# A change to a kernel

A Trainium2 kernel in raw Bass. Each change is traced through the code before it is run; then its result is given, and at the end why.

## The inputs

From the reference program:

~~~python
kernel_name = 'mk_gps_d1_gnn_r8_4f7cbd'
~~~

The reference program's inputs, by name, type and shape:

~~~text
x: float32 [6250, 256]
src: int32 [100000]
dst: int32 [100000]
edge_type_16: int32 [100000]
edge_weight1: float32 [100000, 1]
L0_gnn_weight: float32 [16, 256, 256]
L0_mix_Wqkv: float32 [256, 768]
L0_mix_Wproj: float32 [256, 256]
L0_mix_bproj: float32 [256]
L0_mix_ln_g: float32 [256]
L0_mix_ln_b: float32 [256]
L0_mix_Wg1: float32 [256, 64]
L0_mix_bg1: float32 [64]
L0_mix_Wg2: float32 [64, 256]
L0_mix_bg2: float32 [256]
L0_ffn_router_w: float32 [8, 256]
L0_ffn_w1: float32 [8, 256, 256]
L0_ffn_b1: float32 [8, 256]
L0_ffn_w2: float32 [8, 256, 256]
L0_ffn_b2: float32 [8, 256]
~~~

## The kernel

This version passes the check below. Parts that the changes do not touch are left out, as marked.

~~~python
from contextlib import ExitStack
import concourse.bass as bass
from concourse import mybir
ALU = mybir.AluOpType
ACT = mybir.ActivationFunctionType
AX = mybir.AxisListType
F32 = mybir.dt.float32
F32R = mybir.dt.float32r
I32 = mybir.dt.int32
U32 = mybir.dt.uint32
P = 128
EPS = 1e-5
HI, LO = 0, 1
PASSES = ((HI, HI), (LO, HI), (HI, LO))
class Tally:
    def __init__(self, sem):
        self.sem, self.n = sem, 0
    def inc(self, instruction):
        instruction.then_inc(self.sem, 1)
        self.n = self.n + 1
    def link(self, eng, instruction):
        self.inc(instruction)
        eng.wait_ge(self.sem, self.n)
def gps_layer(nc, x, src, dst, rel, norm, Wr, Wqkv, Wproj, bproj, ln_g, ln_b, Wg1, bg1, Wg2, bg2,
              router_w, w1, b1, w2, b2, out):
    N, C = x.shape
    E = src.shape[0]
    R = Wr.shape[0]
    X = router_w.shape[0]
    G = Wg1.shape[1]
    NT = -(-N // P)
    TAIL = N - (NT - 1) * P
    NP = NT // 2
    CC = C // P
    HEAD = C // 8
    NB = P // HEAD
    EPT = 16
    SUP = 4
    WIN = P
    STEP = 64
    SHIFT = 4
    TAIL_GROUPS = EPT // SUP + 1
    ER = 99
    EB = 8
    ET = ER * EB
    PAD_DST = -100000
    VW = P + 1
    KVW = C + CC * VW
    WC = 4
    AHEAD = 2 * X
    FAR = 1 << 19
    SLOTS = 7
    RING = 16
    assert N * EPT == E and NT == 2 * NP + 1 and NT % SLOTS == 0 and CC == 2
    assert -(-E // P) + SHIFT <= (8 * NP + TAIL_GROUPS) * SUP <= ET and 4 * EB * P == RING * C
    table = nc.dram_tensor("table", [NT * P * R, C], F32).ap()
    kv_d = nc.dram_tensor("kv_d", [NT, P, KVW], F32).ap()
    xt_d = nc.dram_tensor("xt_d", [NT, P, 2 * C], F32).ap()
    hg_d = nc.dram_tensor("hg_d", [NT, G, P], F32).ap()
    dsl_d = nc.dram_tensor("dsl_d", [P, ET], F32).ap()
    gnn_d = nc.dram_tensor("gnn_d", [NT * P, C], F32).ap()
    ctx = ExitStack()
    with ctx:
        def sb(name, shape, dt, where=ctx):
            return where.enter_context(nc.sbuf_tensor(name, shape, dt))
        def sem(name):
            return ctx.enter_context(nc.semaphore(name))
        xres = sb("xres", [P, NT, C], F32)
        wreg = sb("wreg", [P, 2, 4, CC, WC, C], F32R)
        raw = sb("raw", [P, 2, CC * WC * C], F32)
# ... lines 71 to 115 left out
        tt = sb("tt", [P, 2, CC, 2 * P], F32R, two)
# ... lines 117 to 120 left out
        bank = [ctx.enter_context(nc.psum_tensor(f"bank{b}", [P, 512], F32)) for b in range(8)]
# ... lines 122 to 137 left out
        lg = rs[:, 3088:3088 + 2 * X].rearrange("p (a e) -> p a e", a=2)
# ... lines 139 to 193 left out
        var2_ready = sem("var2_ready")
# ... lines 195 to 216 left out
        edge_add = sem("edge_add")
# ... lines 218 to 226 left out
        h_act = sem("h_act")
        h_hi = sem("h_hi")
        h_lo = sem("h_lo")
        y_mm = sem("y_mm")
        y_add = sem("y_add")
# ... lines 232 to 241 left out
        def halves(t):
            return t.bitcast(F32)
        def edge_window(q):
            first = (STEP * q - WIN // 2) % P
            return dbl[:, (P - first) % P:(P - first) % P + P]
        def window_parts(q):
            return [(0, 128, 0)] if q else [(64, 128, -1), (0, 64, 0)]
        def apart(eng):
            eng.sem_inc(waited[eng_names.index(eng.engine)], 1)
        def first_phase_over(eng):
            eng.wait_ge(gnn_mm, 8 * NT)
            eng.wait_ge(bias_in, NT)
            eng.wait_ge(kmax_up, NT)
            eng.wait_ge(hgt_cp, NT)
            eng.wait_ge(kv_cp, 2 * NT)
            for b, n in ((0, NP + 1), (1, NP)):
                eng.wait_ge(xt_st[b], 16 * n)
                eng.wait_ge(kv_st[b], 16 * n)
                eng.wait_ge(hg_st[b], 16 * n)
        def adds_before(i, u):
            return 6 * i + 3 * (u // 2) + 2 * (u % 2) - 1
        @block.sync
        def _(sp):
            sp.wait_ge(cleared, 1)
            for a, v in ((src_r, src), (rel_r, rel), (dst_r, dst), (norm_r, norm.rearrange("e a -> (e a)"))):
                a3 = a.rearrange("p (b e) -> p b e", b=EB)
                first = (ER - SHIFT) * P
                sp.dma_start(a3[SHIFT:ER, 0, :], v[0:first].rearrange("(p e) -> p e", e=P)).then_inc(edges_in, 16)
                mid = first + (EB - 2) * ER * P
                sp.dma_start(a3[:, 1:EB - 1, :], v[first:mid].rearrange("(b p e) -> p b e", p=ER, e=P)).then_inc(edges_in, 16)
# ... lines 272 to 310 left out
            def load_slots(i):
                for s in range(SLOTS):
                    if not isinstance(i, int) or i > 0:
                        sp.wait_ge(ctx_mm, SLOTS * (i - 1) + s + 1)
                    sp.dma_start(slot[:, s, :], kv_d[bass.ds(SLOTS * i + s, 1)].rearrange("a p f -> (a p) f")
                                 ).then_inc(kv_in[s], 16)
# ... lines 317 to 320 left out
            def load_pair(p, nt):
                if not isinstance(p, int) or p > 0:
                    sp.wait_ge(proj_mm, p)
                sp.dma_start(halves(xtp[:, 0:nt, :]), xt_d[bass.ds(2 * p, nt)].rearrange("a p f -> p a f")).then_inc(xtp_in, 16)
                sp.dma_start(hgp[:, 0:nt, :], hg_d[bass.ds(2 * p, nt)].rearrange("a p f -> p a f")).then_inc(xtp_in, 16)
            def store_pair(p, nt):
                sp.wait_ge(y_add, 2 * X * p + X * nt + AHEAD)
                if nt == 2:
                    sp.dma_start(out[0:NP * 2 * P].rearrange("(a p) c -> p a c", p=P)[:, bass.ds(2 * p, 2), :],
                                 xres[:, bass.ds(2 * p, 2), :]).then_inc(out_st, 16)
                else:
                    sp.dma_start(out[(NT - 1) * P:N, :], xres[0:TAIL, NT - 1, :]).then_inc(out_st, 16)
# ... lines 333 to 343 left out
        def _(pool):
# ... lines 345 to 363 left out
            def load_x(i):
                pool.dma_start(xres[:, bass.ds(2 * i, 2), :],
                               x[0:NP * 2 * P].rearrange("(a p) c -> p a c", p=P)[:, bass.ds(2 * i, 2), :]
                               ).then_inc(x_in, 16)
            def load_tail():
                pool.dma_start(xres[0:TAIL, NT - 1, :], x[(NT - 1) * P:N, :]).then_inc(x_in, 16)
# ... lines 370 to 448 left out
            def gathers(i, groups):
                for s in range(groups):
                    if s % 4 == 0:
                        for g in range(4):
                            if not isinstance(i, int) or i > 0:
                                pool.wait_ge(gath[g], 64 * (2 * i - 1 + s // 4))
                        n = min(4, groups - s) * SUP
                        pool.tensor_copy(idxcur[:, s * SUP:s * SUP + n],
                                         gidx[:, bass.ds((8 * i + s) * SUP, n)]).then_inc(idx_cur, 1)
                        pool.wait_ge(idx_cur, 2 * i + s // 4 + 1)
                    if s >= 4 or not isinstance(i, int) or i > 0:
                        pool.wait_ge(msg_lo, SUP * (8 * i + s - 3))
                        apart(pool)
                    for j in range(SUP):
                        pool.indirect_dma_start(
                            stg[:, (s % 4) * SUP + j, :], None, table,
                            bass.IndirectOffsetOnAxis(ap=idxcur[:, s * SUP + j:s * SUP + j + 1], axis=0),
                            bounds_check=NT * P * R - 1, oob_is_err=False).then_inc(gath[s % 4], 16)
                    if s == 0 and not (isinstance(i, int) and i < 2):
                        roots2(i - 2, 2)
            def roots2(p, nt):
                pool.wait_ge(var2_ready, 2 * p + nt)
                apart(pool)
                pc.link(pool, pool.tensor_scalar(ve[:, 0:nt], mv[:, 0:nt, 1], EPS, None, ALU.add))
                pool.tensor_tensor(rstd[:, 0:nt], ve[:, 0:nt], half[:, 0:nt], ALU.pow).then_inc(rstd2_ready, 1)
            gathers(0, 8)
            base = pc.n
            gathers(1, 8)
            with pool.Fori(2, NP) as i:
                pc.n = base + i - 2
                gathers(i, 8)
# ... lines 480 to 484 left out
        def _(act):
            chunks = [Wr[WC * n:WC * n + WC] for n in range(4)] + \
                     [w[WC * n:WC * n + WC] for w in (w1, w2) for n in range(2)]
            def load_chunk(n):
                for c in range(CC):
                    act.dma_start(raw[:, n % 2, :].rearrange("p (c r o) -> p c r o", c=CC, r=WC)[:, c],
                                  chunks[n].rearrange("r (c p) o -> p c r o", p=P)[:, c]).then_inc(raw_in[n % 2], 16)
            def split_hi(n):
                act.wait_ge(raw_in[n % 2], 32 * (n // 2 + 1))
                act.copy(wreg[:, HI, n % 4].rearrange("p c r o -> p (c r o)"), raw[:, n % 2, :]).then_inc(w_hi, 1)
# ... lines 495 to 515 left out
            def table_out(k, j):
                if j % 4 == 0:
                    if not isinstance(k, int) or k > 0:
                        act.wait_ge(tbl_st[j // 4], 16 * k)
                act.wait_ge(gnn_mm, 8 * k + j + 1)
                act.copy(stage[:, j // 4, (j % 4) * 512:(j % 4 + 1) * 512], bank[3 + j % 4][:]).then_inc(tbl_act, 1)
            def xt_high(k, i, b):
                act.wait_ge(xt_psum, k + 1)
                if not isinstance(i, int) or i > 0:
                    act.wait_ge(gnn_mm, 8 * k - 8)
                    act.wait_ge(xt_st[b], 16 * i)
                act.copy(xt[b][:, HI].rearrange("p c n -> p (c n)"), bank[0][:, 0:C]).then_inc(xt_hi, 1)
# ... lines 528 to 561 left out
            def exps(i):
                for s in range(SLOTS):
                    act.wait_ge(k_shift, SLOTS * i + s + 1)
                    act.activation(slot[:, s, 0:C], slot[:, s, 0:C], ACT.Exp).then_inc(k_exp, 1)
            with act.Fori(0, NT // SLOTS) as i:
                exps(i)
            act.wait_ge(setup_pe, 8)
            act.mul(wqc[:, HI].rearrange("p c n -> p (c n)"), bank[4][:], 0.5).then_inc(setup_act, 1)
            first_phase_over(act)
            def msgs(i, s, first):
                S = 8 * i + s
                act.wait_ge(gath[s % 4], 64 * (2 * i + s // 4 + 1))
                if s >= 2 or not first:
                    act.wait_ge(edge_mm, S - 1)
                for j in range(SUP):
                    act.activation(mh[:, (s % 2) * SUP + j, :], stg[:, (s % 4) * SUP + j, :], ACT.Copy,
                                   scale=nrm[:, bass.ds(SUP * S + j, 1)]).then_inc(msg_hi, 1)
            def cols2(t, n):
                return t.rearrange("p (c n) -> p c n", c=CC)[:, :, 0:n]
            def GATE(p, nt):
                act.wait_ge(gate_mm, p + 1)
                for c in range(CC):
                    act.activation(gate[:, c * 256:c * 256 + nt * P], bank[5][:, c * 256:c * 256 + nt * P], ACT.Tanh,
                                   bias=bg2h[:, c:c + 1], scale=0.5).then_inc(gate_act, 1)
                act.wait_ge(og_dve, p + 1)
                act.copy(og[:, HI, :, 0:nt * P], cols2(ogf, nt * P)).then_inc(og_hi, 1)
            def NORM(p, nt):
                act.wait_ge(shift_dve, 2 * p + 2)
                for a in range(nt):
                    xk = xres[:, bass.ds(2 * p + a, 1), :].rearrange("p a c -> p (a c)")
                    act.activation(tn[:, a, :], xk, ACT.Identity, bias=nmr[:, a:a + 1],
                                   scale=rstd[:, a:a + 1]).then_inc(tn_act, 1)
                for a in range(nt):
                    xk = xres[:, bass.ds(2 * p + a, 1), :].rearrange("p a c -> p (a c)")
                    act.activation(xk, xk, ACT.Identity, bias=nmr[:, a:a + 1],
                                   scale=rst1[:, a:a + 1]).then_inc(acc_act, 1)
            def TURN(p, nt):
                act.wait_ge(tt_mm, p + 1)
                act.copy(tt[:, HI, :, 0:nt * P], cols2(bank[5][:], nt * P)).then_inc(tt_hi, 1)
            def LOGIT(p, nt):
                act.wait_ge(gap_dve, p + 1)
                act.activation(th[:, 0:nt], dlt[:, 0:nt], ACT.Tanh, scale=0.5).then_inc(gap_act, 1)
            def COMBT(p, nt):
                act.wait_ge(ct_mm, p + 1)
                act.copy(ct[:, 0:nt * P], bank[5][0:X, 0:nt * P]).then_inc(ct_act, 1)
            def LAYER1(p, nt, e):
                T = X * p + e
                act.wait_ge(h_mm, T + 1)
                if e >= 2 or not isinstance(p, int) or p > 0:
                    act.wait_ge(h_lo, T - 1)
                for c in range(CC):
                    act.activation(hf[e % 2][:, c * 256:c * 256 + nt * P], bank[2 + e % 2][:, c * 256:c * 256 + nt * P],
                                   ACT.Gelu, bias=b1c[:, 2 * e + c:2 * e + c + 1]).then_inc(h_act, 1)
                act.wait_ge(h_act, 2 * T + 2)
                if e >= 2 or not isinstance(p, int) or p > 0:
                    act.wait_ge(y_mm, T - 1)
                act.copy(ht[e % 2][:, HI, :, 0:nt * P], cols2(hf[e % 2], nt * P)).then_inc(h_hi, 1)
            def slot_of(i, s, groups, p1, n1, p2, n2):
                if s == 0 and not isinstance(i, int):
                    act.activation(small[0:1, 120:121], small[0:1, 121:122], ACT.Gelu).then_inc(table_kept, 1)
                if s < groups:
                    msgs(i, s, isinstance(i, int) and i == 0)
                in_slot(s, p1, n1, p2, n2, GATE=GATE, NORM=NORM, TURN=TURN, LOGIT=LOGIT, COMBT=COMBT, LAYER1=LAYER1)
            run(act, slot_of, NP, TAIL_GROUPS)
        @block.vector
        def _(dve):
            ch = Tally(dve_chain)
            dve.sem_inc(y_add, AHEAD)
            dve.memset(src_r, 0)
            dve.memset(rel_r, 0)
            dve.memset(dst_r, PAD_DST)
            dve.memset(norm_r, 0.0).then_inc(cleared, 1)
# ... lines 634 to 686 left out
            def split_lo(n):
                dve.wait_ge(w_hi, n + 1)
                dve.tensor_tensor(wreg[:, LO, n % 4].rearrange("p c r o -> p (c r o)"), raw[:, n % 2, :],
                                  halves(wreg[:, HI, n % 4].rearrange("p c r o -> p (c r o)")),
                                  ALU.subtract).then_inc(w_lo, 1)
# ... lines 692 to 707 left out
            def table_out(k, j):
                if j % 4 == 1:
                    if not isinstance(k, int) or k > 0:
                        dve.wait_ge(tbl_st[j // 4], 16 * k)
                dve.wait_ge(gnn_mm, 8 * k + j + 1)
                dve.tensor_copy(stage[:, j // 4, (j % 4) * 512:(j % 4 + 1) * 512], bank[3 + j % 4][:]).then_inc(tbl_dve, 1)
            def xt_low(k, b):
                dve.wait_ge(xt_hi, k + 1)
                dve.tensor_tensor(xt[b][:, LO].rearrange("p c n -> p (c n)"), bank[0][:, 0:C],
                                  halves(xt[b][:, HI].rearrange("p c n -> p (c n)")), ALU.subtract).then_inc(xt_lo, 1)
# ... lines 718 to 757 left out
            def shifts(i):
                for s in range(SLOTS):
                    dve.wait_ge(kv_in[s], 16 * i + 16)
                    dve.tensor_tensor(slot[:, s, 0:C], slot[:, s, 0:C], kmb[:], ALU.subtract).then_inc(k_shift, 1)
# ... lines 762 to 805 left out
            with dve.Else():
                dve.sem_inc(dve_chain, 3 * ET)
            ch.n = ch.n + 3 * ET
            def msgs(i, s, first):
                S = 8 * i + s
                if s >= 2 or not first:
                    dve.wait_ge(edge_mm, S - 1)
                dve.tensor_tensor(sel[:, (s % 2) * SUP:(s % 2 + 1) * SUP, :],
                                  edge_window(s // 2 % 2).unsqueeze(1).to_broadcast([P, SUP, P]),
                                  dpr[:, bass.ds(SUP * S, SUP)].unsqueeze(2).to_broadcast([P, SUP, P]),
                                  ALU.is_equal).then_inc(sel_done, 1)
                for j in range(SUP):
                    m = (s % 2) * SUP + j
                    dve.wait_ge(msg_hi, SUP * S + j + 1)
                    dve.scalar_tensor_tensor(out=ml[:, m, :], in0=stg[:, (s % 4) * SUP + j, :],
                                             scalar=nrm[:, bass.ds(SUP * S + j, 1)], in1=halves(mh[:, m, :]),
                                             op0=ALU.mult, op1=ALU.subtract).then_inc(msg_lo, 1)
            def adds(i, u):
                dve.wait_ge(edge_mm, 8 * i + min(2 * u + 2, TAIL_GROUPS if isinstance(i, int) and i == NP else 8))
                if not (isinstance(i, int) and i == 0 and u == 0):
                    dve.wait_ge(edge_add, adds_before(i, u))
                for a, b, t in window_parts(u % 2):
                    if isinstance(i, int) and not 0 <= 2 * i + u // 2 + t < NT:
                        continue
                    xk = xres[a:b, bass.ds(2 * i + u // 2 + t, 1), :].rearrange("p a c -> p (a c)")
                    dve.tensor_tensor(xk, bank[u % 2][a:b, 0:C], xk, ALU.add).then_inc(edge_add, 1)
            def cols2(t, n):
                return t.rearrange("p (c n) -> p c n", c=CC)[:, :, 0:n]
            def GATE(p, nt):
                n = nt * P
                dve.wait_ge(gate_act, 2 * p + 2)
                dve.wait_ge(out_mm, p + 1)
                dve.scalar_tensor_tensor(out=cols2(ogf, n), in0=cols2(gate, n), scalar=1.0,
                                         in1=cols2(bank[4][:], n), op0=ALU.add, op1=ALU.mult).then_inc(og_dve, 1)
            def GATE_LOW(p, nt):
                dve.wait_ge(og_hi, p + 1)
                dve.tensor_tensor(og[:, LO, :, 0:nt * P], cols2(ogf, nt * P),
                                  halves(og[:, HI, :, 0:nt * P]), ALU.subtract).then_inc(og_lo, 1)
            def STATS(p, nt):
                xp = xres[:, bass.ds(2 * p, nt), :]
                dve.wait_ge(proj_mm, p + 1)
                ch.link(dve, dve.tensor_tensor(xp, bank[4][:].rearrange("p (a c) -> p a c", a=2)[:, 0:nt], xp, ALU.add))
                apart(dve)
                for a in range(nt):
                    ch.inc(dve.bn_stats(stats[:, a, :], xres[:, bass.ds(2 * p + a, 1), :].rearrange("p a c -> p (a c)")))
                dve.wait_ge(dve_chain, ch.n)
                apart(dve)
                for a in range(nt):
                    dve.bn_aggr(mv[:, a, :], stats[:, a, :]).then_inc(var2_ready, 1)
            def NORM(p, nt):
                dve.wait_ge(rstd2_ready, p + 1)
                dve.scalar_tensor_tensor(out=nmr[:, 0:nt], in0=mv[:, 0:nt, 0], scalar=-1.0, in1=rstd[:, 0:nt],
                                         op0=ALU.mult, op1=ALU.mult).then_inc(shift_dve, 1)
                dve.tensor_scalar(rst1[:, 0:nt], rstd[:, 0:nt], 1.0, None, ALU.add).then_inc(shift_dve, 1)
            def TURN_LOW(p, nt):
                dve.wait_ge(tt_hi, p + 1)
                dve.tensor_tensor(tt[:, LO, :, 0:nt * P], cols2(bank[5][:], nt * P),
                                  halves(tt[:, HI, :, 0:nt * P]), ALU.subtract).then_inc(tt_lo, 1)
            def LOGIT(p, nt):
                dve.wait_ge(logit_mm, p + 1)
                ch.link(dve, dve.tensor_copy(lg[:, 0:nt], bank[4][:, 0:nt * X].rearrange("p (a e) -> p a e", a=nt)))
                apart(dve)
                for a in range(nt):
                    ch.inc(dve.max(top[:, a, :], lg[:, a, :]))
                dve.wait_ge(dve_chain, ch.n)
                apart(dve)
                dve.tensor_tensor(dlt[:, 0:nt], top[:, 0:nt, 0], top[:, 0:nt, 1], ALU.subtract).then_inc(gap_dve, 1)
                for a in range(nt):
                    ch.inc(dve.max_index(smallu[:, a, :], top[:, a, :], lg[:, a, :]))
            def COMB(p, nt):
# ... lines 876 to 884 left out
                dve.wait_ge(dve_chain, ch.n)
                dve.wait_ge(y_add, 2 * X * p + AHEAD)
                dve.tensor_tensor(comb[:, 0:nt], cb2[:, 0:nt], lg[:, 0:nt], ALU.add).then_inc(comb_dve, 1)
            def BIAS2(p, nt):
                dve.wait_ge(b2_mm, p + 1)
                dve.wait_ge(acc_act, 2 * p + nt)
                xp = xres[:, bass.ds(2 * p, nt), :]
                dve.tensor_tensor(xp, bank[4][:].rearrange("p (a c) -> p a c", a=2)[:, 0:nt], xp,
                                  ALU.add).then_inc(b2_add, 1)
            def LOW(p, nt, e):
                n = nt * P
                dve.wait_ge(h_hi, X * p + e + 1)
                dve.tensor_tensor(ht[e % 2][:, LO, :, 0:n], cols2(hf[e % 2], n),
                                  halves(ht[e % 2][:, HI, :, 0:n]), ALU.subtract).then_inc(h_lo, 1)
            def ADD(p, nt, e):
                dve.wait_ge(y_mm, X * p + e + 1)
                if e == 0:
                    dve.wait_ge(b2_add, p + 1)
                else:
                    dve.wait_ge(y_add, 2 * X * p + nt * e + AHEAD)
                for a in range(nt):
                    xk = xres[:, bass.ds(2 * p + a, 1), :].rearrange("p a c -> p (a c)")
                    dve.scalar_tensor_tensor(out=xk, in0=bank[6 + e % 2][:, a * C:(a + 1) * C],
                                             scalar=comb[:, a, e:e + 1], in1=xk, op0=ALU.mult,
                                             op1=ALU.add).then_inc(y_add, 1)
            def slot_of(i, s, groups, p1, n1, p2, n2):
                if not isinstance(i, int) and s == 0:
                    ch.n = ch.base + CHAIN2 * (i - 2)
                if s < groups:
                    msgs(i, s, isinstance(i, int) and i == 0)
                if s == 0 and groups and not (isinstance(i, int) and i == 0):
                    adds(i - 1, 3)
                elif 0 < s <= groups and (s % 2 == 0 or s == groups):
                    adds(i, (s - 1) // 2)
                in_slot(s, p1, n1, p2, n2, GATE=GATE, GATE_LOW=GATE_LOW, STATS=STATS, NORM=NORM, TURN_LOW=TURN_LOW,
                        LOGIT=LOGIT, COMB=COMB, BIAS2=BIAS2, LOW=LOW, ADD=ADD)
            def before_loop():
                ch.base = ch.n
            def after_loop():
                ch.n = ch.base + CHAIN2 * (NP - 2)
            run(dve, slot_of, NP, TAIL_GROUPS, before_loop, after_loop)
        @block.tensor
        def _(pe):
# ... lines 928 to 951 left out
            def three(dst, stat, mov, k0=0, chunks=CC):
                n = 0
                for c in range(chunks):
                    for a, b in PASSES:
                        mm = pe.matmul(dst, stat(a, c), mov(b, c), start=(n == 0), stop=(n == 3 * chunks - 1))
                        n += 1
                return mm
            def turn(k, b):
                pe.wait_ge(xn_ready, k + 1)
                if not isinstance(k, int) or k > 0:
                    pe.wait_ge(xt_lo, k)
                for c in range(CC):
                    mm = pe.transpose(bank[0][:, c * P:(c + 1) * P], xn[b][:, c * P:(c + 1) * P], ident[:])
                mm.then_inc(xt_psum, 1)
            def relations(k, b, j):
                if j % 2 == 0:
                    if j >= 4 or not isinstance(k, int) or k > 0:
                        pe.wait_ge(tbl_act, 4 * k + j // 2 - 1)
                else:
                    if j >= 4 or not isinstance(k, int) or k > 0:
                        pe.wait_ge(tbl_dve, 4 * k + (j - 3) // 2)
                w = 2 * (j % 2)
                three(bank[3 + j % 4][:], lambda a, c: xt[b][:, a, c, :],
                      lambda h, c: wreg[:, h, j // 2, c, w:w + 2, :].rearrange("p r o -> p (r o)")).then_inc(gnn_mm, 1)
# ... lines 976 to 1010 left out
            def contexts(i, first, last):
                for s in range(SLOTS):
                    pe.wait_ge(k_exp, SLOTS * i + s + 1)
                    rows = TAIL if last and s == SLOTS - 1 else P
                    for c in range(CC):
                        mm = pe.matmul(bank[2 + c][:, 0:VW], slot[0:rows, s, c * P:(c + 1) * P],
                                       slot[0:rows, s, C + c * VW:C + (c + 1) * VW],
                                       start=(first and s == 0), stop=(last and s == SLOTS - 1))
                    mm.then_inc(ctx_mm, 1)
# ... lines 1020 to 1026 left out
                    mm = pe.matmul(bank[4][:, d * C + c * P:d * C + (c + 1) * P], wqt[:, c, d * P:(d + 1) * P],
                                   ctxbd[:, c, :], start=True, stop=True)
            mm.then_inc(setup_pe, 1)
            def edges(i, s, groups, first):
                S = 8 * i + s
                u = s // 2
                if s % 2 == 0 and (u >= 2 or not first):
                    pe.wait_ge(edge_add, adds_before(i, u - 1) if u else adds_before(i - 1, 3))
                pe.wait_ge(sel_done, S + 1)
                for j in range(SUP):
                    m = (s % 2) * SUP + j
                    pe.wait_ge(msg_lo, SUP * S + j + 1)
                    pe.matmul(bank[u % 2][:, 0:C], sel[:, m, :], mh[:, m, :], start=(s % 2 == 0 and j == 0), stop=False)
                    mm = pe.matmul(bank[u % 2][:, 0:C], sel[:, m, :], ml[:, m, :], start=False,
                                   stop=(j == SUP - 1 and (s % 2 == 1 or s == groups - 1)))
                mm.then_inc(edge_mm, 1)
            def OUT(p, nt):
                n = nt * P
                pe.wait_ge(xtp_in, 32 * p + 32)
                if not isinstance(p, int) or p > 0:
                    pe.wait_ge(b2_add, p)
                    pe.wait_ge(ct_act, p)
                for v in range(CC):
                    mm = three(bank[4][:, v * 256:v * 256 + n], lambda a, c: wqc[:, a, c, v * P:(v + 1) * P],
                               lambda h, c: xtp[:, 0:nt, h * C + c * P:h * C + (c + 1) * P])
                mm.then_inc(out_mm, 1)
                for v in range(CC):
                    mm = pe.matmul(bank[5][:, v * 256:v * 256 + n], wg2[:, v * P:(v + 1) * P],
                                   hgp[:, 0:nt, :].rearrange("p a n -> p (a n)"), start=True, stop=True)
                mm.then_inc(gate_mm, 1)
            def PROJ(p, nt):
                pe.wait_ge(og_lo, p + 1)
                for a in range(nt):
                    mm = three(bank[4][:, a * C:(a + 1) * C], lambda h, c: og[:, h, c, a * P:(a + 1) * P],
                               lambda h, c: wproj[:, h, c, :])
                mm.then_inc(proj_mm, 1)
            def TURN(p, nt):
                pe.wait_ge(tn_act, 2 * p + nt)
                for a in range(nt):
                    for c in range(CC):
                        mm = pe.transpose(bank[5][:, c * 256 + a * P:c * 256 + (a + 1) * P],
                                          tn[:, a, c * P:(c + 1) * P], ident[:])
                mm.then_inc(tt_mm, 1)
            def LOGIT(p, nt):
                pe.wait_ge(tt_lo, p + 1)
                for a in range(nt):
                    mm = three(bank[4][:, a * X:(a + 1) * X], lambda h, c: tt[:, h, c, a * P:(a + 1) * P],
                               lambda h, c: rwh[:, h, c, :])
                mm.then_inc(logit_mm, 1)
            def COMBT(p, nt):
                pe.wait_ge(comb_dve, p + 1)
                for a in range(nt):
                    mm = pe.transpose(bank[5][0:X, a * P:(a + 1) * P], comb[:, a, :], ident[:])
                mm.then_inc(ct_mm, 1)
            def BIAS2(p, nt):
                pe.wait_ge(ct_act, p + 1)
                pe.wait_ge(gap_dve, p + 1)
                for a in range(nt):
                    mm = pe.matmul(bank[4][:, a * C:(a + 1) * C], ct[:, a * P:(a + 1) * P], b2s[:],
                                   start=True, stop=True)
                mm.then_inc(b2_mm, 1)
            def LAYER1(p, nt, e):
                n = nt * P
                if e == 0:
                    pe.wait_ge(tt_lo, p + 1)
                if e >= 2 or not isinstance(p, int) or p > 0:
                    pe.wait_ge(h_act, 2 * (X * p + e) - 2)
                for v in range(CC):
                    mm = three(bank[2 + e % 2][:, v * 256:v * 256 + n],
                               lambda a, c: wreg[:, a, e // WC, c, e % WC, v * P:(v + 1) * P],
                               lambda h, c: tt[:, h, c, 0:n])
                mm.then_inc(h_mm, 1)
            def LAYER2(p, nt, e):
                pe.wait_ge(h_lo, X * p + e + 1)
                pe.wait_ge(y_add, 2 * X * p + (nt * (e - 1) if e else -2) + AHEAD)
                for a in range(nt):
                    mm = three(bank[6 + e % 2][:, a * C:(a + 1) * C], lambda h, c: ht[e % 2][:, h, c, a * P:(a + 1) * P],
                               lambda h, c: wreg[:, h, 2 + e // WC, c, e % WC, :])
                mm.then_inc(y_mm, 1)
            def slot_of(i, s, groups, p1, n1, p2, n2):
                in_slot(s, p1, n1, p2, n2, OUT=OUT, PROJ=PROJ, TURN=TURN, LOGIT=LOGIT, COMBT=COMBT, BIAS2=BIAS2,
                        LAYER1=LAYER1, LAYER2=LAYER2)
                if s < groups:
                    edges(i, s, groups, isinstance(i, int) and i == 0)
            pe.wait_ge(dve_chain, FLAG_READY)
            far = pe.value_load(flag[0:1, 0:1], min_val=0, max_val=NT * P * R)
            with pe.If(far > 0):
# ... lines 1114 to 1120 left out
EDGE_PREP = 13
WG1_READY = EDGE_PREP + 7
FLAG_READY = WG1_READY + 3
MIXW_READY = FLAG_READY + 3
CHAIN2 = 15
SLOTS_OF_PAIR = (
    ("-COMB", "-LAYER1 1", "-LOW 0", "-COMBT", "-LAYER2 0", "-LOW 1"),
    ("-LAYER1 2", "-BIAS2", "-LAYER2 1", "-ADD 0", "-LOW 2"),
    ("-LAYER1 3", "+OUT", "-LAYER2 2", "-ADD 1", "-LOW 3"),
    ("-LAYER1 4", "+GATE", "-LAYER2 3", "-ADD 2", "+GATE_LOW", "-LOW 4"),
    ("-LAYER1 5", "-LAYER2 4", "+PROJ", "-ADD 3", "-LOW 5"),
    ("-LAYER1 6", "+STATS", "-LAYER2 5", "-ADD 4", "+NORM", "-LOW 6"),
    ("-LAYER1 7", "+TURN", "-LAYER2 6", "-ADD 5", "+TURN_LOW", "-LOW 7"),
    ("-LAYER2 7", "-ADD 6", "+LOGIT", "+LAYER1 0", "-ADD 7"),
)
def in_slot(s, p1, n1, p2, n2, **steps):
    for entry in SLOTS_OF_PAIR[s]:
        name, *expert = entry[1:].split()
        p, nt = (p1, n1) if entry[0] == "+" else (p2, n2)
        if nt and name in steps:
            steps[name](p, nt, *map(int, expert))
def run(eng, slot_of, pairs, tail_groups, before_loop=None, after_loop=None):
    for s in range(8):
        slot_of(0, s, 8, None, 0, None, 0)
    for s in range(8):
        slot_of(1, s, 8, 0, 2, None, 0)
    if before_loop:
        before_loop()
    with eng.Fori(2, pairs) as i:
        for s in range(8):
            slot_of(i, s, 8, i - 1, 2, i - 2, 2)
    if after_loop:
        after_loop()
    for s in range(8):
        slot_of(pairs, s, tail_groups, pairs - 1, 2, pairs - 2, 2)
    for s in range(8):
        slot_of(pairs + 1, s, 0, pairs, 1, pairs - 1, 2)
    for s in range(8):
        slot_of(pairs + 2, s, 0, None, 0, pairs, 1)
_INS = ['x', 'src', 'dst', 'edge_type_16', 'edge_weight1', 'L0_gnn_weight', 'L0_mix_Wqkv', 'L0_mix_Wproj',
        'L0_mix_bproj', 'L0_mix_ln_g', 'L0_mix_ln_b', 'L0_mix_Wg1', 'L0_mix_bg1', 'L0_mix_Wg2', 'L0_mix_bg2',
        'L0_ffn_router_w', 'L0_ffn_w1', 'L0_ffn_b1', 'L0_ffn_w2', 'L0_ffn_b2']
def kernel(**inputs):
# ... lines 1164 to 1169 left out
    for name in _INS:
        a = _np.ascontiguousarray(inputs[name])
        arrays[f"in_{name}"] = a
        args.append(nc.dram_tensor(f"in_{name}", a.shape, _mybir.dt.from_np(a.dtype), kind="ExternalInput").ap())
    args.append(nc.dram_tensor("out_x", inputs["x"].shape, _mybir.dt.float32, kind="ExternalOutput").ap())
# ... lines 1175 to 1178 left out
~~~

## The check

Each version is built for the chip and then run in the instruction-level simulator with its race detector on. The run must end, and the outputs must be finite and agree with the reference within bounds. A version can fail by a data race, a semaphore race, a deadlock, NaN or inf, wrong values, a read of memory that it has not written, or a refusal by the build. The simulator fills memory that was never written with NaN and refuses most reads of bytes that still belong to an earlier tile.

## Change 1, to the kernel above

~~~diff
--- before.py
+++ after.py
@@ -48,6 +48,7 @@
     KVW = C + CC * VW
     WC = 4
     AHEAD = 2 * X
+    BEGUN = 1
     FAR = 1 << 19
     SLOTS = 7
     RING = 16
@@ -258,6 +259,7 @@
                 eng.wait_ge(xt_st[b], 16 * n)
                 eng.wait_ge(kv_st[b], 16 * n)
                 eng.wait_ge(hg_st[b], 16 * n)
+        ALL_ADDS = 3 * NT
         def adds_before(i, u):
             return 6 * i + 3 * (u // 2) + 2 * (u % 2) - 1
         @block.sync
@@ -459,21 +461,21 @@
                     if s >= 4 or not isinstance(i, int) or i > 0:
                         pool.wait_ge(msg_lo, SUP * (8 * i + s - 3))
                         apart(pool)
+                    if s == 7 and not (isinstance(i, int) and i < 1):
+                        roots2(i - 1, 2)
                     for j in range(SUP):
                         pool.indirect_dma_start(
                             stg[:, (s % 4) * SUP + j, :], None, table,
                             bass.IndirectOffsetOnAxis(ap=idxcur[:, s * SUP + j:s * SUP + j + 1], axis=0),
                             bounds_check=NT * P * R - 1, oob_is_err=False).then_inc(gath[s % 4], 16)
-                    if s == 0 and not (isinstance(i, int) and i < 2):
-                        roots2(i - 2, 2)
             def roots2(p, nt):
                 pool.wait_ge(var2_ready, 2 * p + nt)
                 apart(pool)
                 pc.link(pool, pool.tensor_scalar(ve[:, 0:nt], mv[:, 0:nt, 1], EPS, None, ALU.add))
                 pool.tensor_tensor(rstd[:, 0:nt], ve[:, 0:nt], half[:, 0:nt], ALU.pow).then_inc(rstd2_ready, 1)
             gathers(0, 8)
+            gathers(1, 8)
             base = pc.n
-            gathers(1, 8)
             with pool.Fori(2, NP) as i:
                 pc.n = base + i - 2
                 gathers(i, 8)
@@ -568,21 +570,24 @@
             act.wait_ge(setup_pe, 8)
             act.mul(wqc[:, HI].rearrange("p c n -> p (c n)"), bank[4][:], 0.5).then_inc(setup_act, 1)
             first_phase_over(act)
-            def msgs(i, s, first):
+            def MSGS(i, s, groups):
+                if s >= groups:
+                    return
                 S = 8 * i + s
                 act.wait_ge(gath[s % 4], 64 * (2 * i + s // 4 + 1))
-                if s >= 2 or not first:
+                if s >= 2 or not isinstance(i, int) or i > 0:
                     act.wait_ge(edge_mm, S - 1)
                 for j in range(SUP):
                     act.activation(mh[:, (s % 2) * SUP + j, :], stg[:, (s % 4) * SUP + j, :], ACT.Copy,
                                    scale=nrm[:, bass.ds(SUP * S + j, 1)]).then_inc(msg_hi, 1)
             def cols2(t, n):
                 return t.rearrange("p (c n) -> p c n", c=CC)[:, :, 0:n]
-            def GATE(p, nt):
+            def GATE_ACT(p, nt):
                 act.wait_ge(gate_mm, p + 1)
                 for c in range(CC):
                     act.activation(gate[:, c * 256:c * 256 + nt * P], bank[5][:, c * 256:c * 256 + nt * P], ACT.Tanh,
                                    bias=bg2h[:, c:c + 1], scale=0.5).then_inc(gate_act, 1)
+            def GATE_HI(p, nt):
                 act.wait_ge(og_dve, p + 1)
                 act.copy(og[:, HI, :, 0:nt * P], cols2(ogf, nt * P)).then_inc(og_hi, 1)
             def NORM(p, nt):
@@ -595,38 +600,40 @@
                     xk = xres[:, bass.ds(2 * p + a, 1), :].rearrange("p a c -> p (a c)")
                     act.activation(xk, xk, ACT.Identity, bias=nmr[:, a:a + 1],
                                    scale=rst1[:, a:a + 1]).then_inc(acc_act, 1)
-            def TURN(p, nt):
+            def TURN_HI(p, nt):
                 act.wait_ge(tt_mm, p + 1)
                 act.copy(tt[:, HI, :, 0:nt * P], cols2(bank[5][:], nt * P)).then_inc(tt_hi, 1)
-            def LOGIT(p, nt):
+            def WEIGHT(p, nt):
                 act.wait_ge(gap_dve, p + 1)
                 act.activation(th[:, 0:nt], dlt[:, 0:nt], ACT.Tanh, scale=0.5).then_inc(gap_act, 1)
-            def COMBT(p, nt):
+            def COMBT_ACT(p, nt):
                 act.wait_ge(ct_mm, p + 1)
                 act.copy(ct[:, 0:nt * P], bank[5][0:X, 0:nt * P]).then_inc(ct_act, 1)
             def LAYER1(p, nt, e):
                 T = X * p + e
                 act.wait_ge(h_mm, T + 1)
                 if e >= 2 or not isinstance(p, int) or p > 0:
-                    act.wait_ge(h_lo, T - 1)
+                    act.wait_ge(h_lo, T - 1 + BEGUN)
                 for c in range(CC):
                     act.activation(hf[e % 2][:, c * 256:c * 256 + nt * P], bank[2 + e % 2][:, c * 256:c * 256 + nt * P],
                                    ACT.Gelu, bias=b1c[:, 2 * e + c:2 * e + c + 1]).then_inc(h_act, 1)
-                act.wait_ge(h_act, 2 * T + 2)
+                act.wait_ge(h_act, 2 * T + 2 + 2 * BEGUN)
                 if e >= 2 or not isinstance(p, int) or p > 0:
-                    act.wait_ge(y_mm, T - 1)
+                    act.wait_ge(y_mm, T - 1 + BEGUN)
                 act.copy(ht[e % 2][:, HI, :, 0:nt * P], cols2(hf[e % 2], nt * P)).then_inc(h_hi, 1)
             def slot_of(i, s, groups, p1, n1, p2, n2):
                 if s == 0 and not isinstance(i, int):
                     act.activation(small[0:1, 120:121], small[0:1, 121:122], ACT.Gelu).then_inc(table_kept, 1)
-                if s < groups:
-                    msgs(i, s, isinstance(i, int) and i == 0)
-                in_slot(s, p1, n1, p2, n2, GATE=GATE, NORM=NORM, TURN=TURN, LOGIT=LOGIT, COMBT=COMBT, LAYER1=LAYER1)
+                in_slot(i, s, groups, p1, n1, p2, n2, MSGS=MSGS, GATE_ACT=GATE_ACT, GATE_HI=GATE_HI, NORM=NORM,
+                        TURN_HI=TURN_HI, WEIGHT=WEIGHT, COMBT_ACT=COMBT_ACT, LAYER1=LAYER1)
             run(act, slot_of, NP, TAIL_GROUPS)
         @block.vector
         def _(dve):
             ch = Tally(dve_chain)
             dve.sem_inc(y_add, AHEAD)
+            dve.sem_inc(h_lo, BEGUN)
+            dve.sem_inc(h_act, 2 * BEGUN)
+            dve.sem_inc(y_mm, BEGUN)
             dve.memset(src_r, 0)
             dve.memset(rel_r, 0)
             dve.memset(dst_r, PAD_DST)
@@ -806,9 +813,11 @@
             with dve.Else():
                 dve.sem_inc(dve_chain, 3 * ET)
             ch.n = ch.n + 3 * ET
-            def msgs(i, s, first):
+            def MSGS(i, s, groups):
+                if s >= groups:
+                    return
                 S = 8 * i + s
-                if s >= 2 or not first:
+                if s >= 2 or not isinstance(i, int) or i > 0:
                     dve.wait_ge(edge_mm, S - 1)
                 dve.tensor_tensor(sel[:, (s % 2) * SUP:(s % 2 + 1) * SUP, :],
                                   edge_window(s // 2 % 2).unsqueeze(1).to_broadcast([P, SUP, P]),
@@ -829,6 +838,14 @@
                         continue
                     xk = xres[a:b, bass.ds(2 * i + u // 2 + t, 1), :].rearrange("p a c -> p (a c)")
                     dve.tensor_tensor(xk, bank[u % 2][a:b, 0:C], xk, ALU.add).then_inc(edge_add, 1)
+            def WINDOW(i, s, groups):
+                if s == 0 and not (isinstance(i, int) and i == 0):
+                    adds(i - 1, 3)
+                elif 0 < s <= groups:
+                    adds(i, (s - 1) // 2)
+            def LAST_WINDOW(i, s, groups):
+                if groups == s:
+                    WINDOW(i, s, groups)
             def cols2(t, n):
                 return t.rearrange("p (c n) -> p c n", c=CC)[:, :, 0:n]
             def GATE(p, nt):
@@ -844,6 +861,7 @@
             def STATS(p, nt):
                 xp = xres[:, bass.ds(2 * p, nt), :]
                 dve.wait_ge(proj_mm, p + 1)
+                dve.wait_ge(edge_add, ALL_ADDS if isinstance(p, int) and p == NP else adds_before(p + 1, 1))
                 ch.link(dve, dve.tensor_tensor(xp, bank[4][:].rearrange("p (a c) -> p a c", a=2)[:, 0:nt], xp, ALU.add))
                 apart(dve)
                 for a in range(nt):
@@ -852,7 +870,7 @@
                 apart(dve)
                 for a in range(nt):
                     dve.bn_aggr(mv[:, a, :], stats[:, a, :]).then_inc(var2_ready, 1)
-            def NORM(p, nt):
+            def SHIFT(p, nt):
                 dve.wait_ge(rstd2_ready, p + 1)
                 dve.scalar_tensor_tensor(out=nmr[:, 0:nt], in0=mv[:, 0:nt, 0], scalar=-1.0, in1=rstd[:, 0:nt],
                                          op0=ALU.mult, op1=ALU.mult).then_inc(shift_dve, 1)
@@ -861,9 +879,9 @@
                 dve.wait_ge(tt_hi, p + 1)
                 dve.tensor_tensor(tt[:, LO, :, 0:nt * P], cols2(bank[5][:], nt * P),
                                   halves(tt[:, HI, :, 0:nt * P]), ALU.subtract).then_inc(tt_lo, 1)
-            def LOGIT(p, nt):
+            def TOP(p, nt):
                 dve.wait_ge(logit_mm, p + 1)
-                ch.link(dve, dve.tensor_copy(lg[:, 0:nt], bank[4][:, 0:nt * X].rearrange("p (a e) -> p a e", a=nt)))
+                ch.link(dve, dve.tensor_copy(lg[:, 0:nt], bank[5][:, 0:nt * X].rearrange("p (a e) -> p a e", a=nt)))
                 apart(dve)
                 for a in range(nt):
                     ch.inc(dve.max(top[:, a, :], lg[:, a, :]))
@@ -885,9 +903,9 @@
                 dve.wait_ge(dve_chain, ch.n)
                 dve.wait_ge(y_add, 2 * X * p + AHEAD)
                 dve.tensor_tensor(comb[:, 0:nt], cb2[:, 0:nt], lg[:, 0:nt], ALU.add).then_inc(comb_dve, 1)
-            def BIAS2(p, nt):
+            def BIAS2_ADD(p, nt):
                 dve.wait_ge(b2_mm, p + 1)
-                dve.wait_ge(acc_act, 2 * p + nt)
+                dve.wait_ge(y_add, 2 * X * p + nt * 6 + AHEAD)
                 xp = xres[:, bass.ds(2 * p, nt), :]
                 dve.tensor_tensor(xp, bank[4][:].rearrange("p (a c) -> p a c", a=2)[:, 0:nt], xp,
                                   ALU.add).then_inc(b2_add, 1)
@@ -897,8 +915,11 @@
                 dve.tensor_tensor(ht[e % 2][:, LO, :, 0:n], cols2(hf[e % 2], n),
                                   halves(ht[e % 2][:, HI, :, 0:n]), ALU.subtract).then_inc(h_lo, 1)
             def ADD(p, nt, e):
-                dve.wait_ge(y_mm, X * p + e + 1)
+                dve.wait_ge(y_mm, X * p + e + 1 + BEGUN)
                 if e == 0:
+                    dve.wait_ge(acc_act, 2 * p + nt)
+                    dve.wait_ge(comb_dve, p + 1)
+                elif e == 6:
                     dve.wait_ge(b2_add, p + 1)
                 else:
                     dve.wait_ge(y_add, 2 * X * p + nt * e + AHEAD)
@@ -910,14 +931,9 @@
             def slot_of(i, s, groups, p1, n1, p2, n2):
                 if not isinstance(i, int) and s == 0:
                     ch.n = ch.base + CHAIN2 * (i - 2)
-                if s < groups:
-                    msgs(i, s, isinstance(i, int) and i == 0)
-                if s == 0 and groups and not (isinstance(i, int) and i == 0):
-                    adds(i - 1, 3)
-                elif 0 < s <= groups and (s % 2 == 0 or s == groups):
-                    adds(i, (s - 1) // 2)
-                in_slot(s, p1, n1, p2, n2, GATE=GATE, GATE_LOW=GATE_LOW, STATS=STATS, NORM=NORM, TURN_LOW=TURN_LOW,
-                        LOGIT=LOGIT, COMB=COMB, BIAS2=BIAS2, LOW=LOW, ADD=ADD)
+                in_slot(i, s, groups, p1, n1, p2, n2, MSGS=MSGS, WINDOW=WINDOW, LAST_WINDOW=LAST_WINDOW, GATE=GATE,
+                        GATE_LOW=GATE_LOW, STATS=STATS, SHIFT=SHIFT, TURN_LOW=TURN_LOW, TOP=TOP, COMB=COMB,
+                        BIAS2_ADD=BIAS2_ADD, LOW=LOW, ADD=ADD)
             def before_loop():
                 ch.base = ch.n
             def after_loop():
@@ -1027,10 +1043,12 @@
                     mm = pe.matmul(bank[4][:, d * C + c * P:d * C + (c + 1) * P], wqt[:, c, d * P:(d + 1) * P],
                                    ctxbd[:, c, :], start=True, stop=True)
             mm.then_inc(setup_pe, 1)
-            def edges(i, s, groups, first):
+            def SUMS(i, s, groups):
+                if s >= groups:
+                    return
                 S = 8 * i + s
                 u = s // 2
-                if s % 2 == 0 and (u >= 2 or not first):
+                if s % 2 == 0 and (u >= 2 or not isinstance(i, int) or i > 0):
                     pe.wait_ge(edge_add, adds_before(i, u - 1) if u else adds_before(i - 1, 3))
                 pe.wait_ge(sel_done, S + 1)
                 for j in range(SUP):
@@ -1043,13 +1061,14 @@
             def OUT(p, nt):
                 n = nt * P
                 pe.wait_ge(xtp_in, 32 * p + 32)
-                if not isinstance(p, int) or p > 0:
-                    pe.wait_ge(b2_add, p)
-                    pe.wait_ge(ct_act, p)
                 for v in range(CC):
                     mm = three(bank[4][:, v * 256:v * 256 + n], lambda a, c: wqc[:, a, c, v * P:(v + 1) * P],
                                lambda h, c: xtp[:, 0:nt, h * C + c * P:h * C + (c + 1) * P])
                 mm.then_inc(out_mm, 1)
+            def GATES(p, nt):
+                n = nt * P
+                if not isinstance(p, int) or p > 0:
+                    pe.wait_ge(gap_dve, p)
                 for v in range(CC):
                     mm = pe.matmul(bank[5][:, v * 256:v * 256 + n], wg2[:, v * P:(v + 1) * P],
                                    hgp[:, 0:nt, :].rearrange("p a n -> p (a n)"), start=True, stop=True)
@@ -1070,7 +1089,7 @@
             def LOGIT(p, nt):
                 pe.wait_ge(tt_lo, p + 1)
                 for a in range(nt):
-                    mm = three(bank[4][:, a * X:(a + 1) * X], lambda h, c: tt[:, h, c, a * P:(a + 1) * P],
+                    mm = three(bank[5][:, a * X:(a + 1) * X], lambda h, c: tt[:, h, c, a * P:(a + 1) * P],
                                lambda h, c: rwh[:, h, c, :])
                 mm.then_inc(logit_mm, 1)
             def COMBT(p, nt):
@@ -1080,7 +1099,8 @@
                 mm.then_inc(ct_mm, 1)
             def BIAS2(p, nt):
                 pe.wait_ge(ct_act, p + 1)
-                pe.wait_ge(gap_dve, p + 1)
+                if not isinstance(p, int) or p < NP:
+                    pe.wait_ge(var2_ready, 2 * (p + 1) + (1 if isinstance(p, int) and p == NP - 1 else 2))
                 for a in range(nt):
                     mm = pe.matmul(bank[4][:, a * C:(a + 1) * C], ct[:, a * P:(a + 1) * P], b2s[:],
                                    start=True, stop=True)
@@ -1090,24 +1110,22 @@
                 if e == 0:
                     pe.wait_ge(tt_lo, p + 1)
                 if e >= 2 or not isinstance(p, int) or p > 0:
-                    pe.wait_ge(h_act, 2 * (X * p + e) - 2)
+                    pe.wait_ge(h_act, 2 * (X * p + e) - 2 + 2 * BEGUN)
                 for v in range(CC):
                     mm = three(bank[2 + e % 2][:, v * 256:v * 256 + n],
                                lambda a, c: wreg[:, a, e // WC, c, e % WC, v * P:(v + 1) * P],
                                lambda h, c: tt[:, h, c, 0:n])
                 mm.then_inc(h_mm, 1)
             def LAYER2(p, nt, e):
-                pe.wait_ge(h_lo, X * p + e + 1)
+                pe.wait_ge(h_lo, X * p + e + 1 + BEGUN)
                 pe.wait_ge(y_add, 2 * X * p + (nt * (e - 1) if e else -2) + AHEAD)
                 for a in range(nt):
                     mm = three(bank[6 + e % 2][:, a * C:(a + 1) * C], lambda h, c: ht[e % 2][:, h, c, a * P:(a + 1) * P],
                                lambda h, c: wreg[:, h, 2 + e // WC, c, e % WC, :])
                 mm.then_inc(y_mm, 1)
             def slot_of(i, s, groups, p1, n1, p2, n2):
-                in_slot(s, p1, n1, p2, n2, OUT=OUT, PROJ=PROJ, TURN=TURN, LOGIT=LOGIT, COMBT=COMBT, BIAS2=BIAS2,
-                        LAYER1=LAYER1, LAYER2=LAYER2)
-                if s < groups:
-                    edges(i, s, groups, isinstance(i, int) and i == 0)
+                in_slot(i, s, groups, p1, n1, p2, n2, SUMS=SUMS, OUT=OUT, GATES=GATES, PROJ=PROJ, TURN=TURN,
+                        LOGIT=LOGIT, COMBT=COMBT, BIAS2=BIAS2, LAYER1=LAYER1, LAYER2=LAYER2)
             pe.wait_ge(dve_chain, FLAG_READY)
             far = pe.value_load(flag[0:1, 0:1], min_val=0, max_val=NT * P * R)
             with pe.If(far > 0):
@@ -1124,21 +1142,28 @@
 MIXW_READY = FLAG_READY + 3
 CHAIN2 = 15
 SLOTS_OF_PAIR = (
-    ("-COMB", "-LAYER1 1", "-LOW 0", "-COMBT", "-LAYER2 0", "-LOW 1"),
-    ("-LAYER1 2", "-BIAS2", "-LAYER2 1", "-ADD 0", "-LOW 2"),
-    ("-LAYER1 3", "+OUT", "-LAYER2 2", "-ADD 1", "-LOW 3"),
-    ("-LAYER1 4", "+GATE", "-LAYER2 3", "-ADD 2", "+GATE_LOW", "-LOW 4"),
-    ("-LAYER1 5", "-LAYER2 4", "+PROJ", "-ADD 3", "-LOW 5"),
-    ("-LAYER1 6", "+STATS", "-LAYER2 5", "-ADD 4", "+NORM", "-LOW 6"),
-    ("-LAYER1 7", "+TURN", "-LAYER2 6", "-ADD 5", "+TURN_LOW", "-LOW 7"),
-    ("-LAYER2 7", "-ADD 6", "+LOGIT", "+LAYER1 0", "-ADD 7"),
+    ("-LOW 0", "*MSGS", "-LAYER1 1", "-TOP", "*WINDOW", "-LAYER2 0", "-LOW 1", "+OUT", "*SUMS"),
+    ("-WEIGHT", "-COMB", "-ADD 0", "*MSGS", "+GATES", "+GATE_ACT", "-LAYER1 2", "-LAYER2 1", "-LOW 2", "+GATE",
+     "*SUMS"),
+    ("-ADD 1", "+GATE_HI", "+GATE_LOW", "*MSGS", "*WINDOW", "-LAYER1 3", "-LAYER2 2", "-LOW 3", "+PROJ", "*SUMS"),
+    ("-ADD 2", "+STATS", "*MSGS", "-LAYER1 4", "-LAYER2 3", "-LOW 4", "-COMBT", "*SUMS"),
+    ("-ADD 3", "-COMBT_ACT", "*MSGS", "*WINDOW", "-LAYER1 5", "-LAYER2 4", "+SHIFT", "-LOW 5", "*SUMS"),
+    ("-ADD 4", "+NORM", "*MSGS", "*LAST_WINDOW", "-LAYER1 6", "-LAYER2 5", "-LOW 6", "-BIAS2", "*SUMS"),
+    ("-ADD 5", "-BIAS2_ADD", "*MSGS", "*WINDOW", "+TURN", "-LAYER1 7", "+TURN_HI", "-LAYER2 6", "-LOW 7", "*SUMS"),
+    ("+TURN_LOW", "-ADD 6", "*MSGS", "-LAYER2 7", "+LOGIT", "+LAYER1 0", "-ADD 7", "*SUMS"),
 )
-def in_slot(s, p1, n1, p2, n2, **steps):
+def in_slot(i, s, groups, p1, n1, p2, n2, **steps):
     for entry in SLOTS_OF_PAIR[s]:
         name, *expert = entry[1:].split()
-        p, nt = (p1, n1) if entry[0] == "+" else (p2, n2)
-        if nt and name in steps:
-            steps[name](p, nt, *map(int, expert))
+        if name not in steps:
+            continue
+        if entry[0] == "*":
+            if groups:
+                steps[name](i, s, groups)
+        else:
+            p, nt = (p1, n1) if entry[0] == "+" else (p2, n2)
+            if nt:
+                steps[name](p, nt, *map(int, expert))
 def run(eng, slot_of, pairs, tail_groups, before_loop=None, after_loop=None):
     for s in range(8):
         slot_of(0, s, 8, None, 0, None, 0)
~~~

### Trace

1. Hunks in order.
 - BEGUN = 1 and ALL_ADDS = 3*NT are new.
 - Pool: `roots2(i - 1, 2)` at s == 7 replaces `roots2(i - 2, 2)` at s == 0, and `base` moves (var2_ready, rstd2_ready, ve, rstd).
 - ACT: MSGS; GATE is split; TURN_HI, WEIGHT and COMBT_ACT are renames; h_lo, h_act and y_mm waits are offset.
 - DVE: three sem_inc; WINDOW and LAST_WINDOW; STATS waits on edge_add; TOP reads bank 5; BIAS2_ADD runs before ADD 6; ADD 0 has new waits.
 - PE: OUT loses b2_add and ct_act; GATES is split off (bank 5, gap_dve); LOGIT goes to bank 5; BIAS2 waits on var2_ready.
 - The slot table and in_slot are rewritten.

2. Pool roots. Before, gathers(2..NP-1) did pairs 0..NP-3 and gathers(NP) did NP-2. Now gathers(1) does pair 0, the loop does 1..NP-2, and gathers(NP, 5) never reaches s == 7. Is a pair lost or doubled? The old code needed NP-1 and NP after the printed loop; those calls sit in the left-out tail lines, which the diff leaves alone. The new code needs exactly the same two. `base` now includes the one link of gathers(1), so `base + i - 2` at i = 2 is the real count. After the loop base+NP-2 also holds. Counts agree.

3. Can Pool reach roots2 in time? At s = 7 it waits msg_lo >= 4*(8i+4), which is MSGS of slot 3, then var2_ready of pair i-1, from STATS in DVE slot 3. SHIFT on DVE is in slot 4, after MSGS 4, whose gather (s = 4) was issued earlier. No cycle there. Gathers 5 and 6 are also issued before the root. Gather 7 comes after it and is needed only in slot 7.

4. BEGUN. DVE adds 1 to h_lo, 2 to h_act and 1 to y_mm before `cleared`. Every wait on them gains the same amount: ACT `T - 1 + BEGUN`, `2 * T + 2 + 2 * BEGUN`; DVE ADD `+ 1 + BEGUN`; PE LAYER1 `- 2 + 2 * BEGUN`, LAYER2 `+ 1 + BEGUN`. Could the DVE increment and a PE or ACT increment swap roles? At T = 1, PE waits h_act >= 2 (symbolic p = 0), met by DVE's 2. At T = 2 it waits 4: 2 from DVE, 2 from LAYER1 0. DVE's increments precede the first-phase work on which ACT and PE already wait (k_shift, w_lo chains), so they are present before any of these waits. No unshifted wait on the three remains in the printed lines.

5. Edge windows. WINDOW runs at slots 0, 2, 4, 6: adds(i-1,3), adds(i,0), adds(i,1), adds(i,2). Tail groups = 5: slots 0, 2, 4, then LAST_WINDOW at s = 5 gives u = 4//2 = 2; slot 6 fails `0 < s <= groups`. Increments: i = 0 gives 1+1+2+1 = 5 = adds_before(1,0). The tail gives 2+1+1 = 4, total 6NP-1+4 = 6NP+3 = 3*NT. ALL_ADDS is reached. STATS(p) waits adds_before(p+1,1) = 6p+7, after adds(p+1,0) in slot 2; STATS is in slot 3, so it is reachable, and tiles 2p and 2p+1 are complete.

6. Chain count. CHAIN2 = 15: STATS 3, TOP 1+2+2 = 5, leaving 7 for COMB (partly left out). Stage 1 now has STATS(0) only, and `ch.base` is taken after it. Each loop trip holds TOP(p2), COMB(p2), STATS(p1), still 15. Stage NP follows from `ch.base + CHAIN2 * (NP - 2)`.

7. Bank 4, with OUT's b2_add wait gone. OUT(p1) runs in slot 0; the last reader is BIAS2_ADD(p1-2), slot 6 of the stage before. PE slot 0 first runs LAYER2 0 of pair p1-1, waiting y_add >= 16(p1-1) - 2 + AHEAD, so ADD 6 of pair p1-2 is complete. That ADD waited `b2_add, p + 1`. OUT is ordered. For p1 = 1 the reader is STATS(0), ordered by rstd2, SHIFT, tn_act and TURN. BIAS2(p2) in slot 5 overwrites PROJ(p1), read by STATS(p1): var2_ready >= 2(p2+1)+2, or 2NP+1 for p2 = NP-1, whose successor has one tile. For p2 = NP no wait is made, yet ct_act needs COMB(NP), which waits y_add 16NP and so BIAS2_ADD(NP-1).

8. Bank 5. LOGIT(p) waits tt_lo, after TURN_HI and TURN_LOW read it. TOP reads columns 0:nt*X; GATES(p+1) waits gap_dve >= p+1, behind that copy. COMBT(p2) in slot 3 overwrites gates of p1: PE's PROJ(p1) in slot 2 waited og_lo, hence og_hi, og_dve and gate_act. TURN(p1) in slot 6 overwrites what COMBT_ACT reads: BIAS2 in slot 5 waited ct_act. With no p2 (stage 1), PROJ's chain covers it. With no p1 (last stage), COMBT follows TOP through comb_dve. All closed.

9. tt has one buffer. TURN_HI(p1) writes it in slot 6 while LAYER1 7(p2) reads it. Does PE finish first? ACT runs LAYER1 7 before TURN_HI and waits h_mm for that matmul, so yes. The low half follows tt_hi.

10. rstd, nmr, rst1. Pool writes rstd(p) after var2_ready from STATS(p), slot 3. DVE ADD 0(p-1), slot 1, waited acc_act of NORM(p-1), the last ACT reader. nmr and rst1 are rewritten by SHIFT, slot 4, after the same wait. mv: Pool's read precedes rstd2_ready, which SHIFT waited.

11. xres and comb. ADD 0 waits acc_act and comb_dve. BIAS2_ADD waits y_add 16p + 6nt, after ADD 5 in the same slot. ADD 6 waits b2_add and ADD 7 waits 16p + 7nt. The six adds, bias and last two form one chain; the sum is unchanged apart from order. store_pair still waits for all X*nt additions. COMB rewrites comb only after y_add 16p; COMBT(p-1) lies before b2_mm and so before ADD 6(p-1).

12. Deadlock walk, middle trip.
 - Slot 0: DVE LOW 0 needs h_hi from slot 7; TOP needs logit_mm from slot 7; WINDOW needs SUMS 7.
 - Slot 1: COMB needs ACT WEIGHT, first in its slot; GATES needs gap_dve from slot 0; GATE needs gate_act, which ACT issues before LAYER1 2.
 - Slot 2: GATE_LOW needs GATE_HI, first but for nothing on ACT; PROJ needs og_lo.
 - Slot 3: STATS needs proj_mm. Slot 4: COMBT_ACT needs COMBT of slot 3.
 - Slot 5: NORM needs SHIFT; BIAS2 needs ct_act. Slot 6: BIAS2_ADD needs b2_mm; TURN needs tn_act.
 - Slot 7: LOGIT needs TURN_LOW, first on DVE; ADD 7 needs LAYER2 7, which needs only ADD 5.
 - SUMS always follows its MSGS on other engines, and MSGS waits only SUMS two slots back. No cycle appears.

13. OUT(0) and GATES(0) now start two slots earlier. Their set-up waits, wqc and the xtp loads, rest partly on lines left out (before the PE run); OUT's own `xtp_in` wait is kept, and hgp is covered by it because GATES follows OUT on PE. load_pair(p) waits proj_mm >= p, after GATES(p-1). gate, ogf and og are rewritten only behind out_mm or gate_mm of the next pair, which follow PROJ on PE.

14. Weighing. No failure was found. The riskiest new access is OUT's write of bank 4 with the b2_add wait removed; LAYER2's y_add wait together with ADD 6's b2_add wait closes it. The residue is the unseen COMB and Pool tail lines, and how the detector views increments to h_act and y_mm from two engines. The forecast is a pass.

Verdict before the run: it passes the check (chance of passing: 83 in 100).

### Result

The version passed the check.

## Why change 1 passed

A near version failed with a data race:

~~~text
RaceCondition: Single-core race (core 0)
READ(raw) without proper synchronization with prior op WRITE(raw) which is DVE instruction #723, but this READ is only synchronized with DVE instructions through #722.
Prior Instruction I-2981 : DVE TensorTensor wait:S[y_add]>=R[DVE_tmp_2978] out=[dt.float32@raw_set+3072:[[4096, 128], [1, 16]]] in=[dt.float32@raw_set+3136:[[4096, 128], [1, 16]], dt.float32@raw_set+3088:[[4096, 128], [1, 16]]] op=AluOpType.add  update:S[comb_dve]++1
[cut]
~~~

From that version to this one (the hunks that bear on the fault; 5 others are left out):

~~~diff
--- before.py
+++ after.py
@@ -912,7 +916,8 @@
                                   halves(ht[e % 2][:, HI, :, 0:n]), ALU.subtract).then_inc(h_lo, 1)
             def ADD(p, nt, e):
-                dve.wait_ge(y_mm, X * p + e + 1)
+                dve.wait_ge(y_mm, X * p + e + 1 + BEGUN)
                 if e == 0:
                     dve.wait_ge(acc_act, 2 * p + nt)
+                    dve.wait_ge(comb_dve, p + 1)
                 elif e == 6:
                     dve.wait_ge(b2_add, p + 1)
~~~

The weak place is `comb`. Before the change, ADD 0 waited `b2_add`, and behind it stood `b2_mm`, `ct_act`, `ct_mm` and finally `comb_dve`, so the long chain covered DVE's own write. The change puts "-ADD 0" directly after "-COMB" on DVE and moves the `b2_add` wait to e == 6. ADD 0 then reads `scalar=comb[:, a, e:e + 1]` just behind the `tensor_tensor` that writes `comb`. Its `y_mm` and `acc_act` waits do not follow from that write.

`dve.wait_ge(comb_dve, p + 1)` replaces the lost chain. The near version lacks it. Its message names the unsynchronised write as a TensorTensor add that updates `comb_dve`, DVE instruction #723, with the read ordered only through #722. The reader is cut from the message and is likely ADD 0's scalar operand. The later ADDs stand behind ADD 0 by their `y_add` waits, ADD 6 through `b2_add` and the `y_add` wait of BIAS2_ADD.

The deciding rule is in the Trainium skill and agrees with the message: on VectorE, the DRAIN between two instructions does not make a read after write safe, and a per-partition scalar just written can be read stale.

The near version differs also in BEGUN. What that offset alone prevents has not been run and is not shown by this message.

On a chip. No chip run of this version is shown, and a pass in the simulator leaves that open.

The trace in hindsight. The forecast was right. Step 11 closed the deciding place in one clause, "ADD 0 waits acc_act and comb_dve", without noting the chain lost with `b2_add`; step 14 ranked OUT as riskiest instead.
False: step 13, "OUT(0) and GATES(0) now start two slots earlier": OUT moves from slot 2 to 0, but the gate matmuls move from slot 2 to 1. Step 12, LAYER2 7 "needs only ADD 5": it also waits `h_lo`. Step 12, "MSGS waits only SUMS two slots back": ACT also waits `gath`, DVE also `msg_hi`.
Steps 2 and 6 relied on left-out Pool calls, earlier `pc` links and seven COMB links; step 13 on unseen set-up waits. The pass settles, for the simulator, those counts and the two-engine increments of `h_act` and `y_mm`.

To carry over. When a reordering drops a wait on a cross-engine chain, list every write that chain covered, including the same VectorE queue's own write of a per-partition scalar, and find for each a wait that covers it, directly or through another chain, or an explicit drain.
